# A change to a kernel

A Trainium2 kernel in Tile. Each change is traced through the code before it is run; then its result is given, and at the end why.

## The inputs

The reference program's inputs, by name, type and shape:

~~~text
x: float32 [1, 128, 256]
ctx_768: float32 [1, 12544, 192]
L0_xattn_Wq: float32 [256, 256]
L0_xattn_bq: float32 [256]
L0_xattn_Wk: float32 [192, 256]
L0_xattn_bk: float32 [256]
L0_xattn_Wv: float32 [192, 256]
L0_xattn_bv: float32 [256]
L0_xattn_W1: float32 [256, 512]
L0_xattn_b1: float32 [512]
L0_xattn_W2: float32 [512, 256]
L0_xattn_b2: float32 [256]
L0_attn_c_attn_w: float32 [256, 768]
L0_attn_c_attn_b: float32 [768]
L0_attn_c_proj_w: float32 [256, 256]
L0_attn_c_proj_b: float32 [256]
L0_ffn_Wg: float32 [256, 8]
L0_ffn_bg: float32 [8]
L0_ffn_W1: float32 [8, 256, 1024]
L0_ffn_b1: float32 [8, 1024]
L0_ffn_W2: float32 [8, 1024, 256]
L0_ffn_b2: float32 [8, 256]
L1_xattn_Wq: float32 [256, 1024]
L1_xattn_Wk: float32 [192, 1024]
L1_xattn_Wv: float32 [192, 1024]
L1_xattn_Wo: float32 [1024, 256]
L1_xattn_bo: float32 [256]
L1_attn_W: float32 [256, 256]
L1_ffn_router_kernel_DE: float32 [256, 8]
L1_ffn_kernel_gating_EDF: float32 [8, 256, 512]
L1_ffn_kernel_up_EDF: float32 [8, 256, 512]
L1_ffn_kernel_down_EFD: float32 [8, 512, 256]
~~~

## The kernel

This version passes the check below. Parts that the changes do not touch are left out, as marked.

~~~python
# ... lines 1 to 4 stand in the diff
from concourse.masks import make_identity
from concourse._compat import with_exitstack
F32 = mybir.dt.float32
AF = mybir.ActivationFunctionType
ALU = mybir.AluOpType
AX = mybir.AxisListType
P = 128
D = 256
C = 192
SK = 12544
# ... lines 15 to 20 stand in the diff
COL_BQ, COL_BK, COL_XB1, COL_AQK, COL_B1 = 0, 2, 4, 8, 12
COLS = 76
@with_exitstack
# ... lines 24 to 40 stand in the diff
        k, n = ap.shape
        t = pool.tile([P, k // P, n], F32, tag=tag or name, name=name)
        nc.sync.dma_start(t, ap.rearrange("(c p) n -> p c n", p=P))
        return t
    def context_weight(pool, name, ap):
        n = ap.shape[1]
        lo = pool.tile([P, n], F32, tag=name + "_lo", name=name + "_lo")
        hi = pool.tile([P, n], F32, tag=name + "_hi", name=name + "_hi")
        nc.sync.dma_start(lo, ap[0:P, :])
        nc.sync.dma_start(hi[0:64, :], ap[P:C, :])
        nc.sync.dma_start(hi[64:P, :], ap[P:C, :])
        return lo, hi
    ident = const.tile([P, P], F32, name="ident")
    make_identity(nc, ident)
    ones = const.tile([P, P], F32, name="ones")
    nc.gpsimd.memset(ones, 1.0)
    headmask = const.tile([P, 8], F32, name="headmask")
    nc.gpsimd.memset(headmask, 1.0)
    nc.gpsimd.affine_select(
        out=headmask, in_=headmask, compare_op=ALU.is_ge, fill=0.0, base=0,
        pattern=[[-16, 8]], channel_multiplier=1,
    )
    nc.gpsimd.affine_select(
# ... lines 64 to 69 stand in the diff
        out=causal, in_=causal, compare_op=ALU.is_ge, fill=-1e10, base=0,
        pattern=[[-1, P]], channel_multiplier=1,
    )
    rank = const.tile([P, NE], F32, name="rank")
    for e in range(NE):
        nc.gpsimd.memset(rank[:, e : e + 1], float(NE - e))
    eps = const.tile([P, 1], F32, name="eps")
    nc.gpsimd.memset(eps, EPS)
    rows = const.tile([1, ROWS], F32, name="rows")
    cols = const.tile([P, COLS], F32, name="cols")
    nc.sync.dma_start(cols, a["cols"])
    nc.sync.dma_start(rows, a["rows"])
    def add_row(ps, off, n, start=False, rows=rows):
        nc.tensor.matmul(ps, ones[0:1, :], rows[0:1, off : off + n], start=start, stop=True)
# ... lines 84 to 95 left out
    def transposed(pool, t, n, name, tag):
        tT = pool.tile([P, n, P], F32, tag=tag, name=name)
        for g in range(0, n, 4):
            m = min(4, n - g)
            pt = ps_t(f"{name}_ps{g}")
            for i in range(m):
                nc.tensor.transpose(pt[:, i * P : (i + 1) * P], t[:, (g + i) * P : (g + i + 1) * P], ident)
            nc.vector.tensor_copy(tT[:, g : g + m, :].rearrange("p c n -> p (c n)"), pt[:, : m * P])
        return tT
# ... lines 105 to 108 left out
    def block_diagonal(pool, qT, chunk, qbd):
        nc.vector.tensor_tensor(
            qbd[:, 8 * chunk : 8 * chunk + 8, :],
            qT.unsqueeze(1).to_broadcast([P, 8, P]),
            headmask.unsqueeze(2).to_broadcast([P, 8, P]),
            ALU.mult,
        )
    def normalised(pool, acc, hd, name):
        rden = small.tile([P, NH], F32, tag="rden", name=name + "_rden")
        nc.vector.reciprocal(rden, acc[:, :, hd])
        o = pool.tile([P, NH, hd], F32, tag="o", name=name)
        nc.vector.tensor_tensor(
# ... lines 121 to 257 stand in the diff
        pr = small.tile([P, NE], F32, tag="r_e", name=name + "_e")
        nc.scalar.activation(pr, logits, AF.Exp, bias=nmax)
        tot = small.tile([P, 1], F32, tag="r_tot", name=name + "_tot")
        nc.vector.tensor_reduce(tot, pr, AX.X, ALU.add)
        rtot = small.tile([P, 1], F32, tag="r_rtot", name=name + "_rtot")
        nc.vector.reciprocal(rtot, tot)
        prob = small.tile([P, NE], F32, tag="r_p", name=name + "_p")
        nc.vector.tensor_scalar(prob, pr, rtot, None, ALU.mult)
        best = []
        for i in range(2):
# ... lines 268 to 271 left out
            first = small.tile([P, 1], F32, tag=f"r_first{i}", name=f"{name}_first{i}")
# ... lines 273 to 280 left out
        return best
    def combined(best, ws, scale, name):
        w = small.tile([P, NE], F32, tag="r_w", name=name + "_w")
        nc.vector.tensor_scalar(w, best[0][1], ws[0], None, ALU.mult)
        w2 = small.tile([P, NE], F32, tag="r_w2", name=name + "_w2")
        nc.vector.scalar_tensor_tensor(w2, best[1][1], ws[1], w, ALU.mult, ALU.add)
        w3 = small.tile([P, NE], F32, tag="r_w3", name=name + "_w3")
# ... lines 288 to 308 stand in the diff
                    nc.tensor.matmul(
                        pq[:, :P], xwq[:, c, j * P : (j + 1) * P], xnT[:, c, :], start=(c == 0), stop=(c == 1)
                    )
                qT = work.tile([P, P], F32, tag="qT", name=f"x0_qT{j}", bufs=2)
# ... lines 313 to 323 stand in the diff
                for c in range(2):
                    nc.tensor.matmul(
# ... lines 326 to 332 stand in the diff
                    ALU.add, ALU.max,
                )
            py = ps_mm("x0_py")
            for f in range(4):
# ... lines 337 to 342 stand in the diff
            kT = work.tile([P, 2, P], F32, name="a0_kT")
            for j in range(4):
# ... lines 345 to 351 stand in the diff
                    qT = work.tile([P, P], F32, tag="qT", name=f"a0_qT{j}", bufs=2)
                    nc.vector.tensor_scalar(qT, pq[:, :P], b, 0.25, ALU.add, ALU.mult)
                    block_diagonal(work, qT, j, qbd)
                else:
# ... lines 356 to 362 stand in the diff
            nc.vector.tensor_copy(v[:, :, 0:16], pv[:, :D].rearrange("p (h d) -> p h d", d=16))
            acc = work.tile([P, NH, 17], F32, name="a0_acc")
            for g in range(2):
                st = ps_wide(f"a0_s{g}").rearrange("p a (b n) -> p (a b) n", n=P)
                for e in range(8):
                    nc.tensor.matmul(st[:, e, :], qbd[:, 8 * g + e, :], kT[:, g, :], start=True, stop=True)
                sm = work.tile([P, 8, P], F32, tag="sm", name=f"a0_sm{g}", bufs=2)
# ... lines 370 to 376 left out
                pT = transposed(work, p.rearrange("p e n -> p (e n)"), 8, f"a0_pT{g}", tag="apT")
                av = ps_mm(f"a0_av{g}")
# ... lines 379 to 384 left out
                )
            o = normalised(work, acc, 16, "a0_o")
            oT = transposed(work, o, 2, "a0_oT", tag="oT")
            py = ps_mm("a0_py")
            for c in range(2):
                nc.tensor.matmul(py[:, :D], oT[:, c, :], cpw[:, c, :], start=(c == 0), stop=False)
            add_row(py[:, :D], ROW_PROJ, D)
# ... lines 392 to 400 stand in the diff
            nc.tensor.matmul(pl[:, :NE], xnT[:, c, :], wg[:, c, :], start=(c == 0), stop=False)
        add_row(pl[:, :NE], ROW_BG, NE)
        best = router(pl[:, :NE], "f0")
        den = small.tile([P, 1], F32, tag="den", name="f0_den")
        nc.vector.tensor_scalar(den, best[0][0], best[1][0], 1e-6, ALU.add, ALU.add)
        rden = small.tile([P, 1], F32, tag="rden1", name="f0_rden")
# ... lines 407 to 419 stand in the diff
            nc.vector.tensor_tensor(hb, st, b1.unsqueeze(2).to_broadcast([P, 8, P]), ALU.add)
            hT = work.tile([P, 8, P], F32, tag="hT", name=f"f0_hT{e}")
# ... lines 422 to 440 stand in the diff
            for i in range(4):
# ... lines 442 to 462 stand in the diff
        xn, xnT = layernorm(x, "ln4")
        pc = ps_mm("a1_pc")
        for c in range(2):
            nc.tensor.matmul(pc[:, :D], ones, awT[:, c, :], start=(c == 0), stop=(c == 1))
        wsum = work.tile([P, D], F32, name="a1_wsum")
        nc.scalar.copy(wsum, pc[:, :D])
        ps = ps_mm("a1_ps")
# ... lines 470 to 485 left out
        vs = small.tile([P, 1], F32, tag="s_vs", name="a1_vs")
# ... lines 487 to 493 left out
        rs = small.tile([P, 1], F32, tag="s_rs", name="a1_rs")
# ... lines 495 to 506 left out
    with tc.tile_pool(name="l1f", bufs=2) as work:
        _, xnT = layernorm(x, "ln5")
# ... lines 509 to 513 left out
        nc.vector.tensor_tensor(dif, best[1][0], best[0][0], ALU.subtract)
        e2 = small.tile([P, 1], F32, tag="e2", name="f1_e2")
        nc.scalar.activation(e2, dif, AF.Exp)
        den = small.tile([P, 1], F32, tag="den", name="f1_den")
        nc.vector.tensor_scalar(den, e2, 1.0, None, ALU.add)
        rden = small.tile([P, 1], F32, tag="rden1", name="f1_rden")
# ... lines 520 to 536 stand in the diff
            fuse = work.tile([P, 4, P], F32, tag="fuse", name=f"f1_fuse{e}")
            nc.vector.tensor_tensor(fuse.rearrange("p f n -> p (f n)"), st[:, 1, :], act, ALU.mult)
            py = ps_mm(f"f1_py{e}")
            for f in range(4):
                nc.tensor.matmul(py[:, :D], fuse[:, f, :], wd[:, f, :], start=(f == 0), stop=(f == 3))
            y = xp.tile([P, D], F32, tag="x", name=f"x6_{e}")
# ... lines 543 to 587 left out
~~~

## The check

Each version is built for the chip and then run in the instruction-level simulator with its race detector on. The run must end, and the outputs must be finite and agree with the reference within bounds. A version can fail by a data race, a semaphore race, a deadlock, NaN or inf, wrong values, a read of memory that it has not written, or a refusal by the build. The simulator fills memory that was never written with NaN and refuses most reads of bytes that still belong to an earlier tile. Tile gives a tile its slot at its first write; tiles of one tag take their slots in the order in which the code first writes them, while other ready work may be reordered; a deadlock over slots is found when the kernel is built.

## Change 1, to the kernel above

~~~diff
--- before.py
+++ after.py
@@ -1,4 +1,4 @@
-from contextlib import ExitStack
+from contextlib import ExitStack, contextmanager
 import concourse.bass as bass
 import concourse.tile as tile
 from concourse import mybir
@@ -15,6 +15,8 @@
 NH = 16
 NE = 8
 KB = 512
+SB = 1024
+RING = 27
 EPS = 1e-5
 ROW_BV, ROW_XB2, ROW_AV, ROW_PROJ, ROW_BO, ROW_BG = 0, 256, 512, 768, 1024, 1280
 ROWS = 1288
@@ -24,17 +26,27 @@
 def perceiver(ctx: ExitStack, tc: tile.TileContext, a: dict, out: bass.AP):
     nc = tc.nc
     const = ctx.enter_context(tc.tile_pool(name="const", bufs=1))
-    ctxp = ctx.enter_context(tc.tile_pool(name="ctxp", bufs=1))
-    ffnw = ctx.enter_context(tc.tile_pool(name="ffnw", bufs=2))
+    ring = ctx.enter_context(tc.tile_pool(name="ring", bufs=RING))
     xp = ctx.enter_context(tc.tile_pool(name="xp", bufs=2))
     small = ctx.enter_context(tc.tile_pool(name="small", bufs=4))
-    psum = ctx.enter_context(tc.tile_pool(name="psum", bufs=2, space=bass.MemoryType.PSUM))
-    def ps_wide(name):
-        return psum.tile([P, 2, KB], F32, tag="wide", name=name)
-    def ps_t(name):
-        return psum.tile([P, KB], F32, tag="t", name=name)
-    def ps_mm(name):
-        return psum.tile([P, KB], F32, tag="mm", name=name)
+    banks = {}
+    @contextmanager
+    def psum_pool(name, w):
+        with tc.tile_pool(name=name, bufs=2, space=bass.MemoryType.PSUM) as pool:
+            banks["pool"], banks["w"] = pool, w
+            yield pool
+    def ps_s(name):
+        return banks["pool"].tile([P, 2, KB], F32, tag="s", name=name)
+    def ps_w(name):
+        return banks["pool"].tile([P, KB], F32, tag="w", name=name, bufs=banks["w"])
+    def slot(name):
+        return ring.tile([P, 2 * KB], F32, tag="p", name=name)
+    def slot_weight(name, ap):
+        k, n = ap.shape
+        t = slot(name)[:, : (k // P) * n].rearrange("p (c n) -> p c n", n=n)
+        nc.sync.dma_start(t, ap.rearrange("(c p) n -> p c n", p=P))
+        return t
+    ps_wide, ps_t, ps_mm = ps_s, ps_w, ps_w
     x = xp.tile([P, D], F32, tag="x", name="x0")
     nc.sync.dma_start(x, a["x"][0])
     def weight(pool, name, ap, tag=None):
@@ -64,6 +76,11 @@
         out=headmask, in_=headmask, compare_op=ALU.is_ge, fill=0.0, base=15,
         pattern=[[16, 8]], channel_multiplier=-1,
     )
+    parity = const.tile([P, 2], F32, name="parity")
+    for u in range(2):
+        nc.vector.tensor_reduce(
+            parity[:, u : u + 1], headmask.rearrange("p (i u) -> p u i", u=2)[:, u, :], AX.X, ALU.add
+        )
     causal = const.tile([P, P], F32, name="causal")
     nc.gpsimd.memset(causal, 0.0)
     nc.gpsimd.affine_select(
@@ -121,137 +138,67 @@
             o, acc[:, :, 0:hd], rden.unsqueeze(2).to_broadcast([P, NH, hd]), ALU.mult
         )
         return o.rearrange("p h d -> p (h d)")
-    NB = (SK + KB - 1) // KB
-    ctx_lo, ctx_hi = [], []
-    def load_context():
-        for i in range((NB + 1) // 2):
-            k0 = i * 2 * KB
-            w = min(2 * KB, SK - k0)
-            lo = ctxp.tile([P, w], F32, tag=f"ctx_lo{i}", name=f"ctx_lo{i}")
-            hi = ctxp.tile([P, min(KB, w)], F32, tag=f"ctx_hi{i}", name=f"ctx_hi{i}")
-            nc.sync.dma_start(lo, a["ctxT"][0:P, k0 : k0 + w])
-            for s in range(0, w, KB):
-                n = min(KB, w - s)
-                r = 64 * (s // KB)
-                nc.sync.dma_start(hi[r : r + 64, :n], a["ctxT"][P:C, k0 + s : k0 + s + n])
-            ctx_lo.append(lo)
-            ctx_hi.append(hi)
-    def cross_attention(work, name, hd, head_q, wk, wv, bk=None, bv=None):
-        hpc = P // hd
-        ppc = hpc // 2
-        npair = NH // 2
-        acc = work.tile([P, NH, hd + 1], F32, tag="acc", name=name + "_acc", bufs=1)
-        negmax = [
-            work.tile([P, NH], F32, tag=f"negmax{i}", name=f"{name}_negmax{i}", bufs=1) for i in range(2)
-        ]
-        steps = [(b, p) for b in range(NB) for p in range(npair)]
-        kvs, scores = {}, {}
-        def project(t):
-            b, pair = steps[t]
-            if pair % ppc:
-                return
-            j = pair // ppc
-            n = min(KB, SK - b * KB)
-            nk = n // P
-            lo = ctx_lo[b // 2][:, (b % 2) * KB : (b % 2) * KB + n]
-            r = 64 * (b % 2)
-            hi = ctx_hi[b // 2][r : r + 64, :n]
-            js = slice(j * P, (j + 1) * P)
-            pk = ps_mm(f"{name}_pk{b}_{j}")
-            nc.tensor.matmul(pk[:, :n], wk[0][:, js], lo, start=True, stop=False)
-            nc.tensor.matmul(pk[:, :n], wk[1][r : r + 64, js], hi, start=False, stop=True)
-            kT = work.tile([P, KB], F32, tag="kT", name=f"{name}_kT{b}_{j}", bufs=3)
-            if bk is None:
-                nc.scalar.copy(kT[:, :n], pk[:, :n])
-            else:
-                nc.scalar.activation(kT[:, :n], pk[:, :n], AF.Identity, bias=cols[:, bk + j : bk + j + 1])
-            pv = ps_mm(f"{name}_pv{b}_{j}")
-            for kc in range(nk):
+    NS = (SK + SB - 1) // SB
+    def load_context(pool, name, s, bufs):
+        k0 = s * SB
+        n = min(SB, SK - k0)
+        h = n // 2
+        lo = pool.tile([P, SB], F32, tag="ctx_lo", name=name + "_lo", bufs=bufs)
+        hi = pool.tile([P, SB // 2], F32, tag="ctx_hi", name=name + "_hi", bufs=bufs)
+        nc.sync.dma_start(lo[:, :n], a["ctxT"][0:P, k0 : k0 + n])
+        for r in range(2):
+            nc.sync.dma_start(
+                hi[64 * r : 64 * r + 64, :h], a["ctxT"][P:C, k0 + r * h : k0 + (r + 1) * h]
+            )
+        return lo, hi, h
+    def project_keys(name, wk, cx, j):
+        lo, hi, h = cx
+        ps = [ps_w(f"{name}_{r}") for r in range(2)]
+        js = slice(j * P, (j + 1) * P)
+        def tiled():
+            for r in range(2):
+                rs = slice(64 * r, 64 * r + 64)
+                nc.tensor.matmul(ps[r][:, :h], wk[1][rs, js], hi[rs, :h], start=True, stop=False)
+        def whole(r):
+            nc.tensor.matmul(ps[r][:, :h], wk[0][:, js], lo[:, r * h : (r + 1) * h], start=False, stop=True)
+        return ps, tiled, whole
+    def project_values(name, wv, cx, j):
+        lo, hi, h = cx
+        ps = [ps_w(f"{name}_{r}") for r in range(2)]
+        js = slice(j * P, (j + 1) * P)
+        def tiled():
+            for kc in range(h // P):
                 ks = slice(kc * P, (kc + 1) * P)
-                nc.tensor.matmul(pv[:, ks], lo[:, ks], wv[0][:, js], start=True, stop=False)
-                nc.tensor.matmul(pv[:, ks], hi[:, ks], wv[1][r : r + 64, js], start=False, stop=True)
-            v = work.tile([P, 4, hpc, hd + 1], F32, tag="v", name=f"{name}_v{b}_{j}", bufs=3)
-            nc.gpsimd.memset(v[:, :, :, hd : hd + 1], 1.0)
-            src = pv[:, :n].rearrange("p (k h d) -> p k h d", h=hpc, d=hd)
-            if bv is None:
-                nc.vector.tensor_copy(v[:, :nk, :, 0:hd], src)
-            else:
-                for kc in range(nk):
-                    nc.vector.tensor_tensor(
-                        v[:, kc, :, 0:hd], src[:, kc],
-                        bv[:, js].rearrange("p (h d) -> p h d", d=hd), ALU.add,
-                    )
-            kvs[b, j] = (kT, v)
-        def score(t):
-            b, pair = steps[t]
-            n = min(KB, SK - b * KB)
-            kT, _ = kvs[b, pair // ppc]
-            st = ps_wide(f"{name}_s{b}_{pair}")
-            for u in range(2):
-                q, r0, r1 = head_q(2 * pair + u)
-                nc.tensor.matmul(st[:, u, :n], q, kT[r0:r1, :n], start=True, stop=True)
-            scores[t] = st
-        def attend(t):
-            b, pair = steps[t]
-            n = min(KB, SK - b * KB)
-            nk = n // P
-            st = scores.pop(t)
-            _, v = kvs[b, pair // ppc]
-            hs = slice(2 * pair, 2 * pair + 2)
-            now, old = negmax[b % 2], negmax[1 - b % 2]
-            if b == 0:
-                nc.vector.tensor_reduce(now[:, hs], st[:, :, :n], AX.X, ALU.max, negate=True)
-            else:
-                mine = small.tile([P, 2], F32, tag="mine", name=f"{name}_mine{t}")
-                nc.vector.tensor_reduce(mine, st[:, :, :n], AX.X, ALU.max, negate=True)
-                nc.vector.tensor_tensor(now[:, hs], mine, old[:, hs], ALU.min)
-                fall = small.tile([P, 2], F32, tag="fall", name=f"{name}_fall{t}")
-                nc.vector.tensor_tensor(fall, now[:, hs], old[:, hs], ALU.subtract)
-                keep = small.tile([P, 2], F32, tag="keep", name=f"{name}_keep{t}")
-                nc.scalar.activation(keep, fall, AF.Exp)
-            p = work.tile([P, 2, KB], F32, tag="p", name=f"{name}_p{t}", bufs=2)
-            for u in range(2):
-                h = 2 * pair + u
-                nc.scalar.activation(p[:, u, :n], st[:, u, :n], AF.Exp, bias=now[:, h : h + 1])
-            av = ps_mm(f"{name}_av{t}")
-            for u in range(2):
-                pt = ps_t(f"{name}_pt{t}_{u}")
-                for kc in range(nk):
-                    ks = slice(kc * P, (kc + 1) * P)
-                    nc.tensor.transpose(pt[:, ks], p[:, u, ks], ident)
-                pT = work.tile([P, KB], F32, tag="pT", name=f"{name}_pT{t}_{u}", bufs=3)
-                if u == 0:
-                    nc.vector.tensor_copy(pT[:, :n], pt[:, :n])
-                else:
-                    nc.scalar.copy(pT[:, :n], pt[:, :n])
-                e = (2 * pair + u) % hpc
-                for kc in range(nk):
+                for r in range(2):
+                    rs = slice(64 * r, 64 * r + 64)
                     nc.tensor.matmul(
-                        av[:, u * (hd + 1) : (u + 1) * (hd + 1)],
-                        pT[:, kc * P : (kc + 1) * P], v[:, kc, e, :],
-                        start=(kc == 0), stop=(kc == nk - 1),
-                    )
-            if b == 0:
-                nc.vector.tensor_copy(
-                    acc[:, hs, :].rearrange("p h d -> p (h d)"), av[:, : 2 * (hd + 1)]
+                        ps[r][:, ks], hi[rs, ks], wv[1][rs, js], start=(kc == 0), stop=False,
+                        skip_group_check=True,
+                    )
+        def whole(r):
+            for kc in range(h // P):
+                nc.tensor.matmul(
+                    ps[r][:, kc * P : (kc + 1) * P], lo[:, r * h + kc * P : r * h + (kc + 1) * P],
+                    wv[0][:, js], start=False, stop=True, skip_group_check=True,
                 )
-            else:
-                for u in range(2):
-                    h = 2 * pair + u
-                    nc.vector.scalar_tensor_tensor(
-                        acc[:, h, :], acc[:, h, :], keep[:, u : u + 1],
-                        av[:, u * (hd + 1) : (u + 1) * (hd + 1)], ALU.mult, ALU.add,
-                    )
-        project(0)
-        project(1)
-        score(0)
-        for t in range(len(steps)):
-            if t + 2 < len(steps):
-                project(t + 2)
-            if t + 1 < len(steps):
-                score(t + 1)
-            attend(t)
-        return acc
+        return ps, tiled, whole
+    def turned(name, src):
+        pt = ps_w(name)
+        m = src.shape[1]
+        for i in range(m):
+            nc.tensor.transpose(pt[:, i * P : (i + 1) * P], src[:, i, :], ident)
+        return pt[:, : m * P].rearrange("p (m q) -> p m q", q=P)
+    def diagonal(dst, negm):
+        _, m, n, _ = dst.shape
+        nc.vector.tensor_tensor(
+            dst, ident.unsqueeze(1).unsqueeze(1).to_broadcast([P, m, n, P]),
+            negm.rearrange("p (a u) -> p a u", a=m).unsqueeze(3).to_broadcast([P, m, n, P]), ALU.mult,
+        )
+    def evacuated(i, dst, src):
+        if i:
+            nc.scalar.copy(dst, src)
+        else:
+            nc.vector.tensor_copy(dst, src)
     def router(logits, name):
         nmax = small.tile([P, 1], F32, tag="r_nmax", name=name + "_nmax")
         nc.vector.tensor_reduce(nmax, logits, AX.X, ALU.max, negate=True)
@@ -288,21 +235,35 @@
         nc.vector.tensor_scalar(w3, w2, scale, None, ALU.mult)
         return w3
     with tc.tile_pool(name="l0w", bufs=1) as lw:
-        xwq = weight(lw, "xwq", a["L0_xattn_Wq"])
+        xwq = slot_weight("xwq", a["L0_xattn_Wq"])
         xwk = context_weight(lw, "xwk", a["L0_xattn_Wk"])
         xwv = context_weight(lw, "xwv", a["L0_xattn_Wv"])
-        load_context()
-        xw1 = weight(lw, "xw1", a["L0_xattn_W1"])
-        xw2 = weight(lw, "xw2", a["L0_xattn_W2"])
-        caw = weight(lw, "caw", a["L0_attn_c_attn_w"])
-        cpw = weight(lw, "cpw", a["L0_attn_c_proj_w"])
-        with tc.tile_pool(name="l0x", bufs=1) as work:
+        with psum_pool("ps0", 3) as pp, tc.tile_pool(name="l0x", bufs=1) as work:
+            AHEAD, LAG = 4, 13
+            NV = 6
+            sbs = [(j, s) for j in range(2) for s in range(NS)]
+            groups = [(m, g) for m, (j, s) in enumerate(sbs) for g in range(min(SB, SK - s * SB) // 256)]
+            per_octet = len(groups) // 2
+            first = [t % per_octet % 10 == 0 for t in range(len(groups))]
+            last = [t + 1 == len(groups) or first[t + 1] for t in range(len(groups))]
+            range_of, start_of = [], []
+            for t in range(len(groups)):
+                if first[t]:
+                    start_of.append(t)
+                range_of.append(len(start_of) - 1)
+            kTs, ps, mx, spreads, os, deferred = {}, {}, {}, {}, {}, {}
+            vs = [work.tile([P, 8, 152], F32, name=f"x0_v{i}") for i in range(NV)]
+            for v in vs:
+                nc.gpsimd.memset(v, 1.0)
+            acc = [work.tile([P, 2, 4, 17], F32, name=f"x0_acc{j}") for j in range(2)]
+            negmax = [[work.tile([P, 8], F32, name=f"x0_negmax{j}_{i}") for i in range(2)] for j in range(2)]
+            ctxs = {}
             _, xnT = layernorm(x, "ln0")
             pb = ps_mm("bvb_ps")
             add_row(pb[:, :D], ROW_BV, D, start=True)
             bvb = work.tile([P, D], F32, name="bvb")
             nc.vector.tensor_copy(bvb, pb[:, :D])
-            qbd = work.tile([P, NH, P], F32, tag="qbd", name="x0_qbd")
+            qz = work.tile([P, 2, 2, P], F32, name="x0_qz")
             for j in range(2):
                 pq = ps_mm(f"x0_pq{j}")
                 for c in range(2):
@@ -313,11 +274,200 @@
                 nc.vector.tensor_scalar(
                     qT, pq[:, :P], cols[:, COL_BQ + j : COL_BQ + j + 1], 0.25, ALU.add, ALU.mult
                 )
-                block_diagonal(work, qT, j, qbd)
-            acc = cross_attention(
-                work, "x0", 16, lambda h: (qbd[:, h, :], 0, P), xwk, xwv, bk=COL_BK, bv=bvb
-            )
-            o = normalised(work, acc, 16, "x0_o")
+                for u in range(2):
+                    nc.vector.tensor_scalar(qz[:, j, u, :], qT, parity[:, u : u + 1], None, ALU.mult)
+            def pieces(t):
+                if t >= len(groups):
+                    return [], [], []
+                m, g = groups[t]
+                j, s = sbs[m]
+                if g == 0:
+                    ctxs[m] = load_context(work, f"x0_ctx{m}", s, 2)
+                    kTs[m] = work.tile([P, SB], F32, tag="kT", name=f"x0_kT{m}", bufs=3)
+                lo, hi, h = ctxs[m]
+                v = vs[m % NV]
+                bias = cols[:, COL_BK + j : COL_BK + j + 1]
+                tiled, whole, out = [], [], []
+                def keys_out(r, src):
+                    nc.vector.tensor_scalar(kTs[m][:, r * h : (r + 1) * h], src[:, :h], bias, None, ALU.add)
+                def values_out(r, src):
+                    n = h // P
+                    nc.vector.tensor_copy(
+                        v[:, r * n : (r + 1) * n, 0:136].rearrange("p k (h d) -> p k h d", d=17)[:, :, :, 0:16],
+                        src[:, :h].rearrange("p (k h d) -> p k h d", h=8, d=16),
+                    )
+                def first_half(kind, make, w, evacuate):
+                    unit = make(f"x0_{kind}{m}", w, ctxs[m], j)
+                    tiled.append(unit[1])
+                    whole.append(lambda: unit[2](0))
+                    out.append(lambda: evacuate(0, unit[0][0]))
+                    deferred[m, kind] = lambda: unit[2](1), lambda: evacuate(1, unit[0][1])
+                def second_half(kind):
+                    wh, ev = deferred.pop((m, kind))
+                    whole.append(wh)
+                    out.append(ev)
+                short = s == NS - 1
+                if g == 0:
+                    first_half("k", project_keys, xwk, keys_out)
+                if g == 1 or short:
+                    second_half("k")
+                if g == 2 or short:
+                    first_half("v", project_values, xwv, values_out)
+                if g == 3 or short:
+                    second_half("v")
+                return tiled, whole, out
+            def scores(t):
+                m, g = groups[t]
+                st = [ps_s(f"x0_s{t}_{k}") for k in range(2)]
+                for c in range(2):
+                    ks = slice((2 * g + c) * P, (2 * g + c + 1) * P)
+                    for i in range(4):
+                        rs = slice(32 * i, 32 * i + 32)
+                        nc.tensor.matmul(
+                            st[i // 2][:, i % 2, 256 * c : 256 * c + 256], kTs[m][rs, ks],
+                            qz[rs, sbs[m][0]].rearrange("p u q -> p (u q)"), start=True, stop=True,
+                        )
+                return st
+            def maxima(t, st):
+                if first[t]:
+                    return
+                b = range_of[t]
+                if t == start_of[b] + 1:
+                    mx[b] = work.tile([P, 2, 2, KB], F32, tag="mx", name=f"x0_mx{b}")
+                    old = [p.rearrange("p (a n) -> p a n", a=2) for p in ps[t - 1]]
+                else:
+                    old = [mx[b][:, k] for k in range(2)]
+                for k in range(2):
+                    nc.vector.tensor_tensor(mx[b][:, k], st[k], old[k], ALU.max)
+                if last[t]:
+                    nc.vector.tensor_tensor(
+                        mx[b][:, :, :, 0:256], mx[b][:, :, :, 0:256], mx[b][:, :, :, 256:512], ALU.max
+                    )
+            def copies(t, st):
+                ps[t] = [slot(f"x0_p{t}_{k}") for k in range(2)]
+                for k in range(2):
+                    nc.scalar.copy(ps[t][k], st[k].rearrange("p a n -> p (a n)"))
+            def range_maximum(b):
+                j = b // (len(start_of) // 2)
+                now, old = negmax[j][b % 2], negmax[j][1 - b % 2]
+                fresh = b % (len(start_of) // 2) == 0
+                for k in range(2):
+                    hs = slice(4 * k, 4 * k + 4)
+                    pt = ps_w(f"x0_mt{b}_{k}")
+                    for i in range(2):
+                        for u in range(2):
+                            e = 2 * i + u
+                            nc.tensor.transpose(
+                                pt[:, e * P : (e + 1) * P], mx[b][:, k, i, u * P : (u + 1) * P], ident
+                            )
+                    view = pt.rearrange("p (m q) -> p m q", q=P)
+                    if fresh:
+                        nc.vector.tensor_reduce(now[:, hs], view, AX.X, ALU.max, negate=True)
+                    else:
+                        mine = small.tile([P, 4], F32, tag="mine", name=f"x0_mine{b}_{k}")
+                        nc.vector.tensor_reduce(mine, view, AX.X, ALU.max, negate=True)
+                        nc.vector.tensor_tensor(now[:, hs], mine, old[:, hs], ALU.min)
+                    diagonal(mx[b][:, k, :, 256:512].rearrange("p a (u q) -> p a u q", q=P), now[:, hs])
+                if fresh:
+                    return None
+                fall = small.tile([P, 8], F32, tag="fall", name=f"x0_fall{b}")
+                nc.vector.tensor_tensor(fall, now, old, ALU.subtract)
+                keep = small.tile([P, 8], F32, tag="keep", name=f"x0_keep{b}")
+                nc.scalar.activation(keep, fall, AF.Exp)
+                return keep
+            def range_spread(b):
+                spreads[b] = work.tile([P, 2, 2, 256], F32, tag="spread", name=f"x0_spread{b}", bufs=2)
+                for k in range(2):
+                    pb = ps_w(f"x0_mb{b}_{k}")
+                    nc.tensor.matmul(pb, ones, mx[b][:, k, :, 256:512], start=True, stop=True)
+                    nc.scalar.copy(spreads[b][:, k].rearrange("p a n -> p (a n)"), pb)
+            def shifted(t):
+                for k in range(2):
+                    p = ps[t][k].rearrange("p (a c n) -> p a c n", a=2, c=2)
+                    nc.gpsimd.tensor_tensor(
+                        p, p, spreads[range_of[t]][:, k].unsqueeze(2).to_broadcast([P, 2, 2, 256]), ALU.add
+                    )
+            def exponents(t):
+                for k in range(2):
+                    nc.scalar.activation(ps[t][k], ps[t][k], AF.Exp)
+            def attend(t):
+                m, g = groups[t]
+                b = range_of[t]
+                if first[t]:
+                    os[b] = pp.tile([P, KB], F32, tag="o", name=f"x0_o{b}", bufs=1)
+                p = ps.pop(t)
+                v = vs[m % NV]
+                for c in range(2):
+                    for u in range(2):
+                        for i in range(4):
+                            n0 = KB * (i % 2) + 256 * c + P * u
+                            nc.tensor.matmul(
+                                os[b][32 * i : 32 * i + 32, u * P : (u + 1) * P],
+                                v[:, 2 * g + c, 17 * (2 * i + u) : 17 * (2 * i + u) + 32],
+                                p[i // 2][:, n0 : n0 + P],
+                                start=(first[t] and c == 0 and u == 0), stop=(last[t] and c == 1),
+                                skip_group_check=True,
+                            )
+            def collected(b):
+                oT = work.tile([P, 2, P], F32, tag="oT", name=f"x0_oT{b}", bufs=1)
+                nc.vector.tensor_copy(oT.rearrange("p u q -> p (u q)"), os.pop(b)[:, 0:256])
+                return oT
+            def gather(b, oT, keep):
+                pt = turned(f"x0_ot{b}", oT)
+                src = pt.rearrange("p u (i d) -> p u i d", i=4)[:, :, :, 0:17]
+                dst = acc[b // (len(start_of) // 2)]
+                if keep is None:
+                    nc.vector.tensor_copy(dst, src)
+                    return
+                kview = keep.rearrange("p (i u) -> p u i", u=2).unsqueeze(3).to_broadcast([P, 2, 4, 17])
+                nc.gpsimd.tensor_tensor(dst, dst, kview, ALU.mult)
+                nc.vector.tensor_tensor(dst, dst, src, ALU.add)
+            with tc.manual_schedule():
+                for t in range(AHEAD):
+                    for part in pieces(t):
+                        for f in part:
+                            f()
+                keeps = {}
+                for t in range(len(groups) + LAG):
+                    live = t < len(groups)
+                    if t >= LAG:
+                        attend(t - LAG)
+                        if last[t - LAG]:
+                            oT = collected(range_of[t - LAG])
+                    st = scores(t) if live else None
+                    if live:
+                        copies(t, st)
+                        maxima(t, st)
+                    chain = 1 <= t <= len(groups) and last[t - 1]
+                    if chain:
+                        b = range_of[t - 1]
+                        keeps[b] = range_maximum(b)
+                    for part in pieces(t + AHEAD):
+                        for f in part:
+                            f()
+                    if t >= LAG and last[t - LAG]:
+                        gather(range_of[t - LAG], oT, keeps.pop(range_of[t - LAG]))
+                    if chain:
+                        range_spread(b)
+                    if 0 <= t - LAG + 2 < len(groups):
+                        shifted(t - LAG + 2)
+                    if 0 <= t - LAG + 1 < len(groups):
+                        exponents(t - LAG + 1)
+            xw1 = slot_weight("xw1", a["L0_xattn_W1"])
+            xw2 = slot_weight("xw2", a["L0_xattn_W2"])
+            caw = [slot_weight(f"caw{c}", a["L0_attn_c_attn_w"][c * P : (c + 1) * P]) for c in range(2)]
+            cpw = slot_weight("cpw", a["L0_attn_c_proj_w"])
+            om = work.tile([P, D], F32, name="x0_om")
+            for j in range(2):
+                rden = small.tile([P, 8], F32, tag="rden", name=f"x0_rden{j}")
+                rview = rden.rearrange("p (u i) -> p u i", u=2)
+                nc.vector.reciprocal(rview, acc[j][:, :, :, 16])
+                nc.vector.tensor_tensor(
+                    om[:, j * P : (j + 1) * P].rearrange("p (i u d) -> p u i d", u=2, d=16),
+                    acc[j][:, :, :, 0:16], rview.unsqueeze(3).to_broadcast([P, 2, 4, 16]), ALU.mult,
+                )
+            o = work.tile([P, D], F32, name="x0_o")
+            nc.vector.tensor_tensor(o, om, bvb, ALU.add)
             oT = transposed(work, o, 2, "x0_oT", tag="oT")
             ph = ps_mm("x0_ph")
             for f in range(4):
@@ -326,7 +476,7 @@
                         ph[:, f * P : (f + 1) * P], xw1[:, c, f * P : (f + 1) * P], oT[:, c, :],
                         start=(c == 0), stop=(c == 1),
                     )
-            hT = work.tile([P, 4, P], F32, name="x0_hT")
+            hT = slot("x0_hT")[:, :KB].rearrange("p (f n) -> p f n", n=P)
             for f in range(4):
                 nc.vector.tensor_scalar(
                     hT[:, f, :], ph[:, f * P : (f + 1) * P], cols[:, COL_XB1 + f : COL_XB1 + f + 1], 0.0,
@@ -337,6 +487,7 @@
                 nc.tensor.matmul(py[:, :D], hT[:, f, :], xw2[:, f, :], start=(f == 0), stop=False)
             add_row(py[:, :D], ROW_XB2, D)
             x = residual(x, py[:, :D], "x1")
+        ctx.enter_context(psum_pool("ps1", 4))
         with tc.tile_pool(name="l0a", bufs=1) as work:
             _, xnT = layernorm(x, "ln1")
             qbd = work.tile([P, NH, P], F32, tag="qbd", name="a0_qbd")
@@ -345,7 +496,7 @@
                 pq = ps_mm(f"a0_pq{j}")
                 for c in range(2):
                     nc.tensor.matmul(
-                        pq[:, :P], caw[:, c, j * P : (j + 1) * P], xnT[:, c, :], start=(c == 0), stop=(c == 1)
+                        pq[:, :P], caw[c][:, 0, j * P : (j + 1) * P], xnT[:, c, :], start=(c == 0), stop=(c == 1)
                     )
                 b = cols[:, COL_AQK + j : COL_AQK + j + 1]
                 if j < 2:
@@ -356,7 +507,7 @@
                     nc.scalar.activation(kT[:, j - 2, :], pq[:, :P], AF.Identity, bias=b)
             pv = ps_mm("a0_pv")
             for c in range(2):
-                nc.tensor.matmul(pv[:, :D], xnT[:, c, :], caw[:, c, 2 * D : 3 * D], start=(c == 0), stop=False)
+                nc.tensor.matmul(pv[:, :D], xnT[:, c, :], caw[c][:, 0, 2 * D : 3 * D], start=(c == 0), stop=False)
             add_row(pv[:, :D], ROW_AV, D)
             v = work.tile([P, NH, 17], F32, name="a0_v")
             nc.gpsimd.memset(v[:, :, 16:17], 1.0)
@@ -392,9 +543,12 @@
             x = residual(x, py[:, :D], "x2")
     lw = ctx.enter_context(tc.tile_pool(name="l1w", bufs=1))
     wg = weight(lw, "wg", a["L0_ffn_Wg"])
+    awT = weight(lw, "awT", a["L1_attn_WT"])
+    wr = weight(lw, "wr", a["L1_ffn_router_kernel_DE"])
     with tc.tile_pool(name="l0f", bufs=2) as work:
-        b2 = work.tile([1, NE * D], F32, name="f0_b2", bufs=1)
-        nc.sync.dma_start(b2, a["L0_ffn_b2"].rearrange("(o e) d -> o (e d)", o=1))
+        b2s = [slot(f"f0_b2_{i}")[0:1, :] for i in range(2)]
+        for i in range(2):
+            nc.sync.dma_start(b2s[i], a["L0_ffn_b2"][4 * i : 4 * i + 4].rearrange("(o e) d -> o (e d)", o=1))
         _, xnT = layernorm(x, "ln2")
         pl = ps_mm("f0_pl")
         for c in range(2):
@@ -407,13 +561,13 @@
         nc.vector.reciprocal(rden, den)
         we = combined(best, (best[0][0], best[1][0]), rden, "f0")
         for e in range(NE):
-            w1 = weight(ffnw, f"f0_w1_{e}", a["L0_ffn_W1"][e], tag="w1")
-            w2 = weight(ffnw, f"f0_w2_{e}", a["L0_ffn_W2"][e], tag="w2")
+            w1 = [slot_weight(f"f0_w1_{e}_{c}", a["L0_ffn_W1"][e, c * P : (c + 1) * P]) for c in range(2)]
+            w2 = [slot_weight(f"f0_w2_{e}_{c}", a["L0_ffn_W2"][e, c * 512 : (c + 1) * 512]) for c in range(2)]
             st = ps_wide(f"f0_h{e}").rearrange("p a (b n) -> p (a b) n", n=P)
             for f in range(8):
                 for c in range(2):
                     nc.tensor.matmul(
-                        st[:, f, :], w1[:, c, f * P : (f + 1) * P], xnT[:, c, :], start=(c == 0), stop=(c == 1)
+                        st[:, f, :], w1[c][:, 0, f * P : (f + 1) * P], xnT[:, c, :], start=(c == 0), stop=(c == 1)
                     )
             hb = work.tile([P, 8, P], F32, tag="hb", name=f"f0_hb{e}")
             b1 = cols[:, COL_B1 + 8 * e : COL_B1 + 8 * e + 8]
@@ -422,19 +576,20 @@
             nc.scalar.activation(hT, hb, AF.Gelu_apprx_tanh)
             py = ps_mm(f"f0_py{e}")
             for f in range(8):
-                nc.tensor.matmul(py[:, :D], hT[:, f, :], w2[:, f, :], start=(f == 0), stop=False)
-            add_row(py[:, :D], e * D, D, rows=b2)
+                nc.tensor.matmul(py[:, :D], hT[:, f, :], w2[f // 4][:, f % 4, :], start=(f == 0), stop=False)
+            add_row(py[:, :D], (e % 4) * D, D, rows=b2s[e // 4])
             y = xp.tile([P, D], F32, tag="x", name=f"x3_{e}")
             nc.vector.scalar_tensor_tensor(y, py[:, :D], we[:, e : e + 1], x, ALU.mult, ALU.add)
             x = y
-    ywq = weight(lw, "ywq", a["L1_xattn_Wq"])
-    ywk = context_weight(lw, "ywk", a["L1_xattn_Wk"])
-    ywv = context_weight(lw, "ywv", a["L1_xattn_Wv"])
-    ywo = weight(lw, "ywo", a["L1_xattn_Wo"])
-    awT = weight(lw, "awT", a["L1_attn_WT"])
-    wr = weight(lw, "wr", a["L1_ffn_router_kernel_DE"])
     with tc.tile_pool(name="l1x", bufs=1) as work:
+        ywk = context_weight(work, "ywk", a["L1_xattn_Wk"])
+        ywv = context_weight(work, "ywv", a["L1_xattn_Wv"])
+        PASSES, LAG = NH // 2, NS + 1
+        periods = [(j, s) for j in range(PASSES) for s in range(NS)]
+        NP = len(periods)
+        ctxs, kTs, vs, ps, mx, sums, spreads, os = {}, {}, {}, {}, {}, {}, {}, {}
         _, xnT = layernorm(x, "ln3")
+        ywq = [slot_weight(f"ywq{c}", a["L1_xattn_Wq"][c * P : (c + 1) * P]) for c in range(2)]
         qT = work.tile([P, 8, P], F32, name="x1_qT")
         for g in range(2):
             pq = ps_mm(f"x1_pq{g}")
@@ -442,21 +597,195 @@
                 j = 4 * g + i
                 for c in range(2):
                     nc.tensor.matmul(
-                        pq[:, i * P : (i + 1) * P], ywq[:, c, j * P : (j + 1) * P], xnT[:, c, :],
+                        pq[:, i * P : (i + 1) * P], ywq[c][:, 0, j * P : (j + 1) * P], xnT[:, c, :],
                         start=(c == 0), stop=(c == 1),
                     )
             nc.vector.tensor_scalar(
                 qT[:, 4 * g : 4 * g + 4, :].rearrange("p j n -> p (j n)"), pq, 0.125, None, ALU.mult
             )
-        def head_q(h):
-            r = 64 * (h % 2)
-            return qT[r : r + 64, h // 2, :], r, r + 64
-        acc = cross_attention(work, "x1", 64, head_q, ywk, ywv)
-        o = normalised(work, acc, 64, "x1_o")
-        oT = transposed(work, o, 8, "x1_oT", tag="oT")
+        oT = work.tile([P, 8, P], F32, name="x1_oT")
+        def tiles_of(s):
+            n = min(SB, SK - s * SB) // P
+            return [(0, 4), (4, 4)] if n == 8 else [(0, n)]
+        def context(t):
+            ctxs[t] = load_context(work, f"x1_ctx{t}", (t + 1) % NS, 2)
+        def keys(t):
+            j, s = periods[t]
+            kTs[t] = work.tile([P, SB], F32, tag="kT", name=f"x1_kT{t}", bufs=2)
+            cx = ctxs[t - 1]
+            h = cx[2]
+            pk, tiled, whole = project_keys(f"x1_k{t}", ywk, cx, j)
+            def out(r):
+                dst = kTs[t][:, r * h : (r + 1) * h]
+                if r:
+                    nc.scalar.copy(dst, pk[r][:, :h])
+                else:
+                    nc.vector.tensor_copy(dst, pk[r][:, :h])
+            return tiled, whole, out
+        def values(t):
+            j, s = periods[t]
+            vs[t] = work.tile([P, 8, P], F32, tag="v", name=f"x1_v{t}", bufs=3)
+            cx = ctxs[t + LAG - 2]
+            n = cx[2] // P
+            pv, tiled, whole = project_values(f"x1_v{t}", ywv, cx, j)
+            def out(r):
+                nc.scalar.copy(
+                    vs[t][:, r * n : (r + 1) * n, :].rearrange("p k d -> p (k d)"), pv[r][:, : n * P]
+                )
+            return tiled, whole, out
+        def scores(t):
+            j, s = periods[t]
+            sts = []
+            for i, (c0, n) in enumerate(tiles_of(s)):
+                st = ps_s(f"x1_s{t}_{i}")
+                for c in range(n):
+                    ks = slice((c0 + c) * P, (c0 + c + 1) * P)
+                    for u in range(2):
+                        rs = slice(64 * u, 64 * u + 64)
+                        nc.tensor.matmul(
+                            st[:, u, c * P : (c + 1) * P], kTs[t][rs, ks], qT[rs, j, :], start=True, stop=True
+                        )
+                sts.append(st[:, :, : n * P])
+            return sts
+        def scores_kept(p, n):
+            return p.rearrange("p (a n) -> p a n", a=2)[:, :, : n * P]
+        def copies(t, sts):
+            ps[t] = []
+            for i, st in enumerate(sts):
+                p = slot(f"x1_p{t}_{i}")
+                nc.scalar.copy(scores_kept(p, st.shape[2] // P), st)
+                ps[t].append(p)
+        def maxima(t, sts):
+            j, s = periods[t]
+            for i, st in enumerate(sts):
+                n = st.shape[2] // P
+                if s == 0 and i == 0:
+                    mx[j] = work.tile([P, 2, KB], F32, tag="mx", name=f"x1_mx{j}")
+                    continue
+                old = scores_kept(ps[t][0], 4) if s == 0 and i == 1 else mx[j][:, :, : n * P]
+                nc.vector.tensor_tensor(mx[j][:, :, : n * P], st, old, ALU.max)
+            if s == NS - 1:
+                for w in (256, 128):
+                    nc.vector.tensor_tensor(mx[j][:, :, :w], mx[j][:, :, :w], mx[j][:, :, w : 2 * w], ALU.max)
+        def pass_maximum(j):
+            pt = turned(f"x1_mt{j}", mx[j][:, :, 0:P])
+            negm = small.tile([P, 2], F32, tag="negm", name=f"x1_negm{j}")
+            nc.vector.tensor_reduce(negm, pt, AX.X, ALU.max, negate=True)
+            diagonal(mx[j][:, :, P : 2 * P].unsqueeze(2), negm)
+        def pass_spread(j):
+            spreads[j] = work.tile([P, 2, P], F32, tag="spread", name=f"x1_spread{j}", bufs=2)
+            pb = ps_w(f"x1_mb{j}")
+            nc.tensor.matmul(pb[:, : 2 * P], ones, mx[j][:, :, P : 2 * P], start=True, stop=True)
+            nc.scalar.copy(spreads[j].rearrange("p u q -> p (u q)"), pb[:, : 2 * P])
+        def shifted(t):
+            j, s = periods[t]
+            for p, (c0, n) in zip(ps[t], tiles_of(s)):
+                v = p.rearrange("p (a c q) -> p a c q", a=2, q=P)[:, :, :n, :]
+                nc.gpsimd.tensor_tensor(
+                    v, v, spreads[j].unsqueeze(2).to_broadcast([P, 2, n, P]), ALU.add
+                )
+        def exponents(t):
+            j, s = periods[t]
+            for p, (c0, n) in zip(ps[t], tiles_of(s)):
+                v = scores_kept(p, n)
+                nc.scalar.activation(v, v, AF.Exp)
+        def attend(t):
+            j, s = periods[t]
+            o = ps_w(f"x1_o{t}")
+            total = sum(n for c0, n in tiles_of(s))
+            for p, (c0, n) in zip(ps[t], tiles_of(s)):
+                for c in range(n):
+                    for u in range(2):
+                        us = slice(64 * u, 64 * u + 64)
+                        n0 = KB * u + c * P
+                        nc.tensor.matmul(
+                            o[us, 0:P], vs[t][:, c0 + c, us], p[:, n0 : n0 + P], start=(c0 + c == 0),
+                            stop=(c0 + c == total - 1), skip_group_check=True,
+                        )
+            return o
+        def added(t, o):
+            j, s = periods[t]
+            for i, (p, (c0, n)) in enumerate(zip(ps[t], tiles_of(s))):
+                v = scores_kept(p, n)
+                if s == 0 and i == 0:
+                    sums[j] = work.tile([P, 2, KB], F32, tag="sums", name=f"x1_sums{j}", bufs=2)
+                    continue
+                dst = sums[j][:, :, : n * P]
+                old = scores_kept(ps[t][0], 4) if s == 0 else dst
+                nc.vector.tensor_tensor(dst, v, old, ALU.add)
+            if s == 0:
+                os[j] = work.tile([P, P], F32, tag="o", name=f"x1_oacc{j}", bufs=2)
+                nc.vector.tensor_copy(os[j], o[:, 0:P])
+            else:
+                nc.vector.tensor_tensor(os[j], o[:, 0:P], os[j], ALU.add)
+            del ps[t]
+        def pass_end(j):
+            pd = ps_w(f"x1_den{j}")
+            for c in range(4):
+                for u in range(2):
+                    nc.tensor.matmul(
+                        pd[64 * u : 64 * u + 64, 0:P], ones[:, 0:64], sums[j][:, u, c * P : (c + 1) * P],
+                        start=(c == 0), stop=(c == 3), skip_group_check=True,
+                    )
+            rden = work.tile([P, P], F32, tag="rd", name=f"x1_rden{j}")
+            nc.vector.reciprocal(rden, pd[:, 0:P])
+            nc.vector.tensor_tensor(oT[:, j, :], os[j], rden, ALU.mult)
+        with tc.manual_schedule():
+            context(-1)
+            tiled, whole, evict = keys(0)
+            tiled()
+            for r in range(2):
+                whole(r)
+            for r in range(2):
+                evict(r)
+            for t in range(NP + LAG + 1):
+                before, live = t - LAG, t < NP
+                o = attend(before) if 0 <= before < NP else None
+                if before > 0 and before % NS == 0:
+                    pass_end(before // NS - 1)
+                sts = scores(t) if live else None
+                if t + 1 < NP or 0 <= t - LAG + 2 < NP:
+                    context(t)
+                units = [keys(t + 1)] if t + 1 < NP else []
+                nk = len(units)
+                if 0 <= t - LAG + 2 < NP:
+                    units.append(values(t - LAG + 2))
+                for u in units:
+                    u[0]()
+                if live:
+                    copies(t, sts)
+                if o is not None:
+                    added(before, o)
+                if live:
+                    maxima(t, sts)
+                for u in units[:nk]:
+                    u[1](0)
+                    u[1](1)
+                for u in units[:nk]:
+                    u[2](0)
+                end = live and periods[t][1] == NS - 1
+                if end:
+                    for u in units[:nk]:
+                        u[2](1)
+                    pass_maximum(periods[t][0])
+                for u in units[nk:]:
+                    u[1](0)
+                    u[1](1)
+                if end:
+                    pass_spread(periods[t][0])
+                if 0 <= t - LAG + 1 < NP:
+                    shifted(t - LAG + 1)
+                    exponents(t - LAG + 1)
+                for u in units[:nk]:
+                    if not end:
+                        u[2](1)
+                for u in units[nk:]:
+                    u[2](0)
+                    u[2](1)
+        ywo = [slot_weight(f"ywo{i}", a["L1_xattn_Wo"][512 * i : 512 * i + 512]) for i in range(2)]
         py = ps_mm("x1_py")
         for j in range(8):
-            nc.tensor.matmul(py[:, :D], oT[:, j, :], ywo[:, j, :], start=(j == 0), stop=False)
+            nc.tensor.matmul(py[:, :D], oT[:, j, :], ywo[j // 4][:, j % 4, :], start=(j == 0), stop=False)
         add_row(py[:, :D], ROW_BO, D)
         x = residual(x, py[:, :D], "x4")
     with tc.tile_pool(name="l1a", bufs=1) as work:
@@ -520,17 +849,15 @@
         nc.vector.reciprocal(rden, den)
         we = combined(best, (1.0, e2), rden, "f1")
         for e in range(NE):
-            gu = ffnw.tile([P, 2, 2, 512], F32, tag="w1", name=f"f1_gu{e}")
-            nc.sync.dma_start(gu[:, 0], a["L1_ffn_kernel_gating_EDF"][e].rearrange("(c p) f -> p c f", p=P))
-            nc.sync.dma_start(gu[:, 1], a["L1_ffn_kernel_up_EDF"][e].rearrange("(c p) f -> p c f", p=P))
-            wd = weight(ffnw, f"f1_wd{e}", a["L1_ffn_kernel_down_EFD"][e], tag="w2")
+            gu = [slot_weight(f"f1_{k}{e}", a[f"L1_ffn_kernel_{k}_EDF"][e]) for k in ("gating", "up")]
+            wd = slot_weight(f"f1_wd{e}", a["L1_ffn_kernel_down_EFD"][e])
             st = ps_wide(f"f1_h{e}")
             for i in range(2):
                 for f in range(4):
                     fs = slice(f * P, (f + 1) * P)
                     for c in range(2):
                         nc.tensor.matmul(
-                            st[:, i, fs], gu[:, i, c, fs], xnT[:, c, :], start=(c == 0), stop=(c == 1)
+                            st[:, i, fs], gu[i][:, c, fs], xnT[:, c, :], start=(c == 0), stop=(c == 1)
                         )
             act = work.tile([P, 512], F32, tag="act", name=f"f1_act{e}")
             nc.scalar.activation(act, st[:, 0, :], AF.Silu)
~~~

### Trace

1. The diff in order.
- Header: adds `contextmanager`, `SB = 1024` and `RING = 27`.
- Pools: `ctxp` and `ffnw` go. A ring of 27 slots of 4 KiB (tag `p`) and PSUM pools with tags `s` (two banks), `w` (one bank, `bufs=banks["w"]`) and `o` replace them.
- `parity` is new, from `headmask`.
- `cross_attention` goes. `project_keys`, `project_values`, `turned` and `diagonal` come in.
- x0 becomes a software pipeline under `tc.manual_schedule()`, in pool `ps0` with w = 3.
- The a0 and f0 weights move to ring slots, and `ps1` has w = 4.
- x1 becomes a second pipeline. The f1 weights move to slots.

2. PSUM totals. `ps0`: `s` takes 2 x 2 = 4 banks, `w` takes 3 and `o` takes 1, which makes 8. `ps1`: 4 + 4 = 8. Both fit exactly, and `ps0` has no spare bank.

3. x0 counts. SK = 12544 = 12 x 1024 + 256, so NS = 13 and the last superblock has n = 256 and h = 128. Groups per octet are 12 x 4 + 1 = 49. Ranges start at 0, 10, 20, 30 and 40, five per octet, and the last has 9 groups.

4. Does the ring hold x0? At trip t, `attend(t - LAG)` comes before `copies(t)`. Groups t-12 to t are then live: 13 x 2 = 26 slots of 27. `xwq` is read before the loop and frees its slot. Closed.

5. Does `shifted` read a spread that does not exist? Group 0 is shifted at trip 11, and `range_spread(0)` runs at trip 10, because `last[9]` holds. `mx[1]` is first written at trip 11, after range 0's chain. Closed by that order.

6. Row tiles in one bank? x0 scores write `st[i // 2][:, i % 2, ...]`, one bank per 32-row tile. `project_keys` and `project_values` give each 64-row tile its own `ps[r]`. x1 scores use bank u. The Trainium skill's PSUM page says different row tiles may not share a bank at once, and here none do.

7. Accumulation bits. In `attend`, `start` is set only for c = 0, u = 0, once per 32-partition quadrant. That clears the quadrant's bits over the bank, so u = 1 overwrites and later groups add. `project_values` starts at kc = 0 only, which is likewise sound. The widest stationary slice ends at 17*7 + 32 = 151 <= 152, inside bytes set by the memset of 1.0.

8. The `w` slots in x0, normal superblock. At g = 0, `first_half("k", ...)` first-writes pk0 and pk1 in `tiled`. `whole(0)` and evacuation 0 free pk0, and pk1 waits until g = 1. A range chain adds two `w` tiles: at most three live. At g = 2 and g = 3 the values do the same. Three slots suffice.

9. The `w` slots in x0, short superblock. m = 12 is group 48, so it comes at trip t = 44 through `pieces(48)`. Here `short` is true and g = 0, so all four branches run. `tiled` = [keys tiled, values tiled]; `whole` = [k0, k1, v0, v1]; `out` = [k0, k1, v0, v1]. The caller runs `for part in pieces(t + AHEAD): for f in part: f()`, hence every `tiled` before any `whole`, and every `whole` before any `out`. First writes are pk0, pk1, pv0, pv1: four tiles of tag `w` with three buffers.

10. Can pv1 get a slot? Slots of earlier tiles are free by then: m = 11's values finished at group 47, through trip 43's pieces, and trip 44 has no range chain. pk0, pk1 and pv0 fill the three. pv1's first write needs pk0's release, which follows `keys_out(0, ...)` on VectorE. That reads the result of `whole(0)`, a TensorE matmul placed after the values' tiled matmuls on the same engine. Kept in written order, TensorE waits for VectorE, and VectorE waits for a later TensorE instruction: a cycle. Could the `whole` matmuls move ahead? Outside a manual schedule ready work may be reordered. The block sits in `with tc.manual_schedule():`, whose name and hand-placed interleaving indicate written order on each engine. Its exact rule is not printed, and this is the remaining doubt.

11. Does x1 have the same shape? At a steady trip it has o, pk0, pk1, pv0 and pv1: five tiles for four slots. There pv1 waits for `added(before, o)` on VectorE, which needs only `attend`, already earlier on TensorE. This resolves across engines, so per-engine order is workable there. In x0 the release hangs on TensorE itself, so it does not resolve.

12. The ring in x1. LAG = 14. Any 14 consecutive periods hold at least one short one, so at most 27 slots. `copies(t)` needs the slots of t - 14, freed by `attend` and `added`, neither of which waits for `copies(t)`. Closed at exactly 27.

13. x1 data. `context(t)` loads (t+1) % 13. `keys(t + 1)` uses that same index, and `values(t - 12)` needs (t-12) % 13 = (t+1) % 13. `mx[j]` and `sums[j]` are first written whole at i = 1 of s = 0. The short period is read only through n = 2 views. No unwritten read appears.

14. SBUF in x0. Ring 110592 bytes, `xwk`/`xwv` 4096, tag `x` of `xp` 2048, constants about 7.1 KB, the `l0x` pool about 78.5 KB: about 202 KB of about 212,800 bytes. The `small` pool and layernorm tiles are partly unseen, so the total cannot be closed.

15. Engines. GpSimd touches only SBUF in `shifted` and `gather`. Each VectorE operation takes at most one PSUM input. `parity` is written before `qz` reads it.

16. Weighing. Values, bits and bounds hold. The four first writes against three `w` buffers in the short superblock form a cycle on every run if TensorE keeps the written order. The forecast is a slot deadlock found at build, with doubt over how strictly the manual schedule holds order.

Verdict before the run: it deadlocks (chance of passing: 32 in 100).

### Result

The version deadlocked.

~~~text
DeadlockException: Deadlock detected!
Tile x0_ctx14_lo_2336 (needed by I-2338, InstDMACopy from kernel.py::148) is waiting for a slot of tag 'ctx_lo' of pool 'l0x' (bufs=2); all of that tag's slots are held by x0_ctx12_lo_2079, x0_ctx13_lo_2137.
Tile x0_v12_1_2088 (needed by I-2092, InstMatmult from kernel.py::174) is waiting for a slot of tag 'w' of pool 'ps0' (bufs=3); all of that tag's slots are held by x0_k12_0_2085, x0_k12_1_2086, x0_v12_0_2087.
If the tiles on a line above must be live at the same time, raise bufs= for their tag or give some of them another tag.
  line 911, in kernel: with tile.TileContext(nc) as tc:
~~~

## Trying a fix

Steps 9 and 10 found it: `x0_v12_1` wants a fourth `w` slot while `x0_k12_0`, `x0_k12_1` and `x0_v12_0` hold all three. The `ctx_lo` line follows: `ctx12` waits for the stuck projections. A repair must evacuate the short superblock's keys before its values begin; `ps0` has no spare bank.

~~~diff
--- before.py
+++ after.py
@@ -308,4 +308,6 @@
                     out.append(ev)
                 short = s == NS - 1
+                if short:
+                    whole = out = tiled
                 if g == 0:
                     first_half("k", project_keys, xwk, keys_out)
@@ -316,5 +318,5 @@
                 if g == 3 or short:
                     second_half("v")
-                return tiled, whole, out
+                return [tiled] if short else [tiled, whole, out]
             def scores(t):
                 m, g = groups[t]
~~~

In the short superblock one list now runs keys tiled, whole 0, evacuation 0, whole 1, evacuation 1, then the values likewise. `x0_v12_1` waits only for earlier work, and m = 25 takes the same path. Trips 44 and 93 have no range chain or gather, so three slots suffice. Each bank keeps its matmul order. Left open are the SBUF total and faults in x1 that the deadlock may have hidden; its `w` and ring counts close. Chance of passing: 80 in 100.

The patched version passed the check.

The run confirms the cause and that three `w` slots serve the short superblock; the SBUF total and x1, left open in the forecast, also pass the check, though the patched version was not run on a chip. The patch cures the fault: keys are evacuated before values begin, at m = 12 and m = 25. It gives up issuing the keys' and values' `tiled` matmuls together there. The forecast's sentence "A repair must evacuate the short superblock's keys before its values begin" asks for more than the fault needs: with `whole(0)` and `keys_out(0, ...)` of the keys placed before the first write of `x0_v12_1`, only `x0_k12_1`, `x0_v12_0` and `x0_v12_1` would need the three slots. The printed code shows no other place to mend.

## Why change 1 failed

The rule comes from the check and the message: a tile takes its slot at its first write, so a tile beyond the tag's buffers must wait for a release, and that release must not depend, directly or through another engine, on work ordered behind the waiting instruction. Here `keys_out(0, ...)` on VectorE needs `whole(0)`, which stands behind the waiting matmul on TensorE. Before the change, `project` in `cross_attention` copied `pk` out to `kT` before the first matmul into `pv`, and no `tc.manual_schedule()` enclosed it.

On a chip. The build stops while the instructions are being ordered, so no program exists and nothing reaches a chip.

The trace in hindsight. The forecast was right, by the real cause, and steps 9 and 10 decided it. One count in step 8 is false: "A range chain adds two `w` tiles"; a chain trip adds four, two in `range_maximum` and two in `range_spread`, though not all at once. The result settles step 10's doubt in effect: no matmul moved ahead to break the cycle. Step 11's five tiles for four slots are borne out by the patched version, which leaves that code unchanged. Step 14's space total stayed open on unseen tiles; the patched version built.

To carry over. In a hand-ordered pipeline with few slots per tag, walk through each shape of trip, above all the one with the shortened superblock, where steps usually spread over several trips merge into one, and compare the tag's buffers with the first writes that are ordered ahead of the work that the first release needs.
